# A change to a kernel

A Trainium2 kernel in raw Bass for eight cores. Each change is traced through the code before it is run; then its result is given, and at the end why.

## The inputs

From the reference program:

~~~python
kernel_name = 'mk_prb_d1_jaxref_2048_8f03e5'
def setup_inputs(seed: int = 0):
    np.random.seed(seed)
    _w = jnp.asarray
    def _L0_attn_setup():
        import jax, jax.numpy as jnp
        import numpy as np
        N_HEADS = 16
        D_HEAD = 128
        D_MODEL = 2048
        MAXLEN = 2048
        key = jax.random.key(seed)
        ks = jax.random.split(key, 9)
        b, t = (2, 2048)
        hd = N_HEADS * D_HEAD
        init = 0.02
        return {'x': jax.random.normal(ks[0], (b, t, D_MODEL), dtype=jnp.float32), 'Wq': jax.random.normal(ks[1], (D_MODEL, hd), dtype=jnp.float32) * init, 'bq': jnp.zeros((hd,), dtype=jnp.float32), 'Wk': jax.random.normal(ks[2], (D_MODEL, hd), dtype=jnp.float32) * init, 'bk': jnp.zeros((hd,), dtype=jnp.float32), 'Wv': jax.random.normal(ks[3], (D_MODEL, hd), dtype=jnp.float32) * init, 'bv': jnp.zeros((hd,), dtype=jnp.float32), 'Wo': jax.random.normal(ks[4], (hd, D_MODEL), dtype=jnp.float32) * init, 'bo': jnp.zeros((D_MODEL,), dtype=jnp.float32)}
    _L0_attn_in = _L0_attn_setup()
    def _L0_ffn_setup():
        import jax, jax.numpy as jnp
        import numpy as np
        GROUP_SIZE = 64
        def ternary_quant(w_fp32, g=GROUP_SIZE):
            w = w_fp32.astype(jnp.bfloat16)
            w_g = w.reshape(-1, g)
            scale = jnp.clip(jnp.mean(jnp.abs(w_g), axis=-1, keepdims=True), 1e-08, None)
            q = jnp.clip(jnp.round(w_g / scale), -1, 1)
            w_hat = (q * scale).reshape(w.shape)
            return w + jax.lax.stop_gradient(w_hat - w)
        def rms_norm(x):
            eps = jnp.finfo(x.dtype).eps.astype(jnp.float32)
            xf = x.astype(jnp.float32)
            inv = jax.lax.rsqrt(jnp.mean(xf * xf, axis=-1, keepdims=True) + eps)
            return (xf * inv).astype(x.dtype)
        key = jax.random.key(seed)
        k1, k2, k3 = jax.random.split(key, 3)
        B, S, D = (2, 2048, 2048)
        H = 4 * D
        x = jax.random.normal(k1, (B, S, D), dtype=jnp.float32).astype(jnp.bfloat16)
        w_gate_up = jax.random.normal(k2, (2 * H, D), dtype=jnp.float32) * 0.02
        w_proj = jax.random.normal(k3, (D, H), dtype=jnp.float32) * 0.02
        return {'x': x, 'w_gate_up': w_gate_up, 'w_proj': w_proj}
    _L0_ffn_in = _L0_ffn_setup()
    _d = {
        "L0_attn_x": _L0_attn_in["x"],
        "L0_attn_Wq": _L0_attn_in["Wq"],
        "L0_attn_bq": _L0_attn_in["bq"],
        "L0_attn_Wk": _L0_attn_in["Wk"],
        "L0_attn_bk": _L0_attn_in["bk"],
        "L0_attn_Wv": _L0_attn_in["Wv"],
        "L0_attn_bv": _L0_attn_in["bv"],
        "L0_attn_Wo": _L0_attn_in["Wo"],
        "L0_attn_bo": _L0_attn_in["bo"],
        "L0_ffn_w_gate_up": _L0_ffn_in["w_gate_up"],
        "L0_ffn_w_proj": _L0_ffn_in["w_proj"],
    }
    _x0 = _d["L0_attn_x"]
    _d["L0_attn_x"] = jax.random.normal(jax.random.fold_in(jax.random.key(seed), 1), (4, 2048, 2048), dtype=_x0.dtype)
    del _x0
    return _d
~~~

## The kernel

This version passes the check below. Parts that the changes do not touch are left out, as marked.

~~~python
import numpy as np
import ml_dtypes
import concourse.bass as bass
import concourse.mybir as mybir
from concourse.bass_utils import run_bass_kernel_spmd
BF = ml_dtypes.bfloat16
F32 = mybir.dt.float32
BF16 = mybir.dt.bfloat16
U32 = mybir.dt.uint32
AF = mybir.ActivationFunctionType
AL = mybir.AluOpType
AX = mybir.AxisListType
T = 2048
TQ = 1024
D = 2048
NH = 16
NC_ = 16
FFH = 8192
EPS_LN = 1e-5
EPS_RMS = float(np.finfo(np.float32).eps)
SCL = float(1.0 / np.float32(np.sqrt(np.float64(128))))
BIG = 1.0e30
NGU = 64
NDN = 32
NPR = NGU + NDN
# ... lines 26 to 29 left out
def pieces(i):
    n = 256 * (i + 1)
    return [n] if i < 4 else [1024, n - 1024]
# ... lines 33 to 49 left out
UNITS, FILLS = proj_units()
UNIT_AT = {u: n for n, u in enumerate(UNITS)}
def head_items(h):
    n = len(FILLS[h][1])
    return [x for x in (HEAD8 if n > 4 else HEAD4) if x[0] != "F" or x[1] < n]
def build_nc():
    nc = bass.Bass("TRN2", target_bir_lowering=False, dynamic_dma_scratch_size=8192)
    def din(name, shape, dt=F32):
        return nc.dram_tensor(name, shape, dt, kind="ExternalInput").ap()
    x_d = din("x_p", [16, 128, D])
    xt_d = din("x_t", [16, 128, TQ])
    wq_d = din("wq_p", [16, 128, D])
    wk_d = din("wk_p", [16, 128, D])
    wv_d = din("wv_p", [4, 128, 16 * 512])
    wo_d = din("wo_p", [16, 128, D])
    wf_d = din("wf_p", [NPR, 128, 4096])
    bias_d = din("bias_p", [128, 64])
    mask_d = din("mask_p", [128, 256])
    on4_d = din("on4", [128, 128], BF16)
    out_d = nc.dram_tensor("out", [16, 128, TQ], F32, kind="ExternalOutput").ap()
    acc_d = nc.dram_tensor("accd", [16, 128, TQ], F32, kind="Internal").ap()
    SB = nc.SBUF_PARTITION_SIZE_BYTES
    BASE = 8192 + 512
    KB = 1024
    def at(name, cols, dt, o):
        n = cols * (2 if dt == BF16 else 4)
        assert o >= BASE and o + n <= SB, (name, o, n)
        return nc.alloc_sbuf_tensor_at(name, [128, cols], dt, offset=o)
    o = BASE
    bias = at("bias", 64, F32, o); o += 256
    mask = at("mask", 256, F32, o); o += KB
    on4 = at("on4s", 128, BF16, o); o += 256
    onf = at("onf", 128, F32, o); o += 512
    bqs = at("bqs", 16, F32, o); o += 64
    st = [at("st%d" % i, 24, F32, o + 128 * i) for i in range(2)]; o += 256
    sm = [at("sm%d" % i, 8, F32, o + 32 * i) for i in range(4)]; o += 128
    C2 = o
    silu = [at("silu%d" % i, 512, F32, o + 2 * KB * i) for i in range(2)]; o += 4 * KB
    hsq = at("hsq", 512, F32, o); o += 2 * KB
    acc = at("acc", 1024, F32, o); o += 4 * KB
    gs = at("gs", 256, F32, o); o += KB
    ghi = at("ghi", 256, BF16, o); o += 512
    glo = at("glo", 256, BF16, o); o += 512
    sc = [at("sc%d" % i, 256, BF16, o + 512 * i) for i in range(2)]; o += KB
    RW = o
    w = [at("w%d" % i, 4096, BF16, RW + 8 * KB * i) for i in range(4)]
    a2 = at("a2", 4096, BF16, RW + 32 * KB)
    XO = RW + 40 * KB
    XT = [at("XT_own", 16 * TQ, BF16, XO)]
    HO = XO + 32 * KB
    assert HO + 128 * KB <= SB, (HO, SB)
    Hb = at("Hb", 64 * TQ, BF16, HO)
    V = [at("V%d" % i, 16 * 512, BF16, HO + 16 * KB * i) for i in range(2)]
    PTB = at("PTB", 16 * 512, BF16, HO + 32 * KB)
    WvB = at("WvB", 16 * 512, BF16, HO + 32 * KB)
    WvA = at("WvA", 16 * 512, BF16, HO + 48 * KB)
    XT.append(at("XT_oth", 16 * TQ, BF16, HO + 64 * KB))
    Qb = at("Qb", 16 * TQ, BF16, HO + 96 * KB)
    Xf = [at("Xf%d" % i, D, F32, HO + 96 * KB + 8 * KB * i) for i in range(3)]
    XN = [at("XN%d" % i, D, BF16, HO + 120 * KB + 4 * KB * i) for i in range(2)]
    KT = [at("KT%d" % i, T, BF16, C2 + 4 * KB * i) for i in range(2)]
    Ss = [at("Ss%d" % i, T, F32, RW + 8 * KB * i) for i in range(2)]
    Pb = [at("Pb%d" % i, T, BF16, RW + 16 * KB + 4 * KB * i) for i in range(2)]
    Wk = [at("Wk%d" % i, D, BF16, RW + 24 * KB + 4 * KB * i) for i in range(2)]
    PTA = at("PTA", 8 * 512, BF16, RW + 32 * KB)
    Wq = [at("Wq%d" % i, D, BF16, RW + 4 * KB * i) for i in range(6)]
    Wo = [at("Wo%d" % i, D, BF16, HO + 64 * KB + 4 * KB * i) for i in range(3)]
    xr = [at("xr%d" % i, TQ, F32, HO + 76 * KB + 4 * KB * i) for i in range(2)]
    ev = [at("ev%d" % i, TQ, F32, HO + 84 * KB + 4 * KB * i) for i in range(2)]
    inv = at("inv", TQ, F32, XO)
    act_ = [at("act%d" % i, TQ, F32, XO + 4 * KB * (1 + i)) for i in range(3)]
    ost = [at("ost%d" % i, TQ, F32, XO + 4 * KB * (4 + i)) for i in range(3)]
    PS = nc.alloc_psum_tensor("PS", [128, 4096], F32)
    def bank(n, lo=0, hi=512):
        return PS[:, n * 512 + lo:n * 512 + hi]
    names = ["cst", "misc", "dve", "x_ld0", "x_ld1", "x_ld2", "ln_var", "ln_std", "xn_done",
             "xt_st0", "xt_st1", "pu_mm", "pu_ev", "s_mm", "s_ev", "ex_done", "p_done",
             "pt_st0", "pt_st1", "pv_mm", "o_ev", "om_mm", "om_ev", "g_mm", "red", "hi_done",
             "lo_done", "sc_done", "abs_done", "qt_done", "pr_mm", "gu_mm", "silu_done", "h_done",
             "sq_done", "acc_done", "rms_mm", "rms_std", "inv_done", "dn_mm", "dn_ev",
             "wk_ld0", "wk_ld1", "wv2_ld", "wv3_ld"]
    names += ["wvA_ld%d" % i for i in range(4)] + ["wvB_ld%d" % i for i in range(4)]
    names += ["wq_ld%d" % i for i in range(6)] + ["wo_ld%d" % i for i in range(3)]
    names += ["xr_ld0", "xr_ld1", "ev_st0", "ev_st1"] + ["w_ld%d" % i for i in range(4)]
    names += ["ac_ld%d" % i for i in range(3)] + ["out_st%d" % i for i in range(3)]
    S = {n: nc.alloc_semaphore(n) for n in names}
    def w_stat(j, u, c):
        k = (u * 16 + c) * 128
        return w[j % 4][:, k:k + 128]
# ... lines 139 to 187 left out
    def pe_pv(e, h, half):
        g = h // 4
        n = 4 * h + 2 * (half + 1)
        e.wait_ge(S["pu_ev"], UNIT_AT[("V", g, 15)] + 1)
        e.wait_ge(S["pt_st0"], 16 * n)
        e.wait_ge(S["pt_st1"], 16 * n)
        if h:
            e.wait_ge(S["o_ev"], 2 * h - 1 + half)
        last = 7 if half == 0 else 15
        pt = PTB if half else PTA
        for j in range(last + 1):
            i0 = max(0, j // 2 - 4 * half)
            ii = e.matmul(bank(6 + half, i0 * 128, 512),
                          V[g % 2][:, j * 512 + (h % 4) * 128:j * 512 + (h % 4) * 128 + 128],
                          pt[:, j * 512 + i0 * 128:(j + 1) * 512],
                          start=(j == 0), stop=(j == last))
        ii.then_inc(S["pv_mm"], 1)
    def pe_gsum(e, j):
        e.wait_ge(S["hi_done"], j + 1)
        if j >= 2:
            e.wait_ge(S["sc_done"], j - 1)
        e.matmul(bank(6 + j % 2, 0, 256), on4[:, :], ghi[:, :], start=True, stop=False)
        e.wait_ge(S["lo_done"], j + 1)
        e.matmul(bank(6 + j % 2, 0, 256), on4[:, :], glo[:, :], start=False,
                 stop=True).then_inc(S["g_mm"], 1)
    def pe_oproj(e, dd, half, h0, h1):
        for h in range(h0, h1):
            ii = e.matmul(bank(2 * (dd % 3) + half), Wo[dd % 3][:, h * 128:(h + 1) * 128],
                          Qb[:, h * TQ + half * 512:h * TQ + half * 512 + 512],
                          start=(h == 0), stop=(h == 15))
        return ii
    def pe_prog(e):
        for n in range(FILLS[0][0]):
            pe_unit(e, n)
        for h in range(NH):
            for kind, i in head_items(h):
# ... lines 224 to 229 left out
                elif h:
                    pe_pv(e, h - 1, 1)
        e.wait_ge(S["o_ev"], 30)
        e.wait_ge(S["pu_ev"], len(UNITS))
        for dd in (2, 0, 1):
# ... lines 235 to 239 left out
        pe_pv(e, 15, 1)
        e.wait_ge(S["o_ev"], 32)
        for dd in range(16):
            if dd >= 3:
                e.wait_ge(S["wo_ld%d" % (dd % 3)], 16 * (dd // 3 + 1))
                e.wait_ge(S["om_ev"], 2 * (dd - 3) + 2)
            for half in range(2):
                pe_oproj(e, dd, half, 15 if dd < 3 else 0, 16).then_inc(S["om_mm"], 1)
            if dd == 8:
                pe_gsum(e, 0)
            if dd == 13:
                pe_gsum(e, 1)
        for j in range(NGU):
            e.wait_ge(S["qt_done"], j + 1)
            for half in range(2):
                n = 2 * j + half
                bk = 2 * ((n + 1) % 3)
                if n < 3:
                    e.wait_ge(S["om_ev"], 2 * 16 - 4 + 2 * n if n < 2 else 32)
                else:
                    e.wait_ge(S["h_done"], n - 2)
                for u in range(2):
                    for c in range(16):
                        k = c * TQ + half * 512
                        ii = e.matmul(bank(bk + u), w_stat(j, u, c), XT[0][:, k:k + 512],
                                      start=(c == 0), stop=(c == 15))
                ii.then_inc(S["gu_mm"], 1)
                if half == 0:
                    pe_gsum(e, j + 2)
        for dd in range(16):
            bk = 2 * ((dd + 2) % 3)
            if dd == 0:
                e.wait_ge(S["h_done"], 2 * NGU)
            elif dd >= 3:
                e.wait_ge(S["dn_ev"], 2 * (dd - 3) + 2)
            for q in range(2):
                j = NGU + 2 * dd + q
                e.wait_ge(S["qt_done"], j + 1)
                for u in range(2):
                    for c in range(16):
                        k = ((2 * q + u) * 16 + c)
                        for half in range(2):
                            ii = e.matmul(bank(bk + half), w_stat(j, u, c),
                                          Hb[:, k * TQ + half * 512:k * TQ + half * 512 + 512],
                                          start=(k == 0), stop=(k == 63))
                    if u == 0 and j + 2 < NPR:
                        pe_gsum(e, j + 2)
                ii.then_inc(S["dn_mm"], 1)
                if dd == 0 and q == 0:
                    e.wait_ge(S["acc_done"], 2 * NGU + 1)
                    for half in range(2):
                        ii = e.matmul(bank(2 * ((dd + 3) % 3) + half), onf[:, :],
                                      acc[:, half * 512:(half + 1) * 512], start=True, stop=True)
                    ii.then_inc(S["rms_mm"], 1)
                if dd == 0 and q == 1:
                    e.wait_ge(S["inv_done"], 1)
    def act_unit(e, n):
        kind, a, b = UNITS[n]
        bk = 4 + n % 2
        e.wait_ge(S["pu_mm"], n + 1)
        if kind == "V":
            if a >= 2 and b == 0:
                e.wait_ge(S["pv_mm"], 8 * (a - 1))
            ii = e.activation(V[a % 2][:, b * 512:(b + 1) * 512], bank(bk), AF.Copy)
        elif kind == "Q":
            dst = Qb[:, :].rearrange("p (h i c r) -> p h i c r", h=16, i=8, c=16)[:, b::2, :, a, :]
            src = bank(bk).rearrange("p (k r i) -> p k i r", k=8, r=8)
            ii = e.activation(dst, src, AF.Identity, bias=bqs[:, a:a + 1], scale=-SCL)
        else:
            dst = KT[a % 2][:, :].rearrange("p (k s x) -> p k s x", s=2, x=128)
            dst = dst[:, 4 * (b % 2):4 * (b % 2) + 4, b // 2, :]
            src = bank(bk).rearrange("p (k x) -> p k x", x=128)
            ii = e.activation(dst, src, AF.Identity, bias=bias[:, 16 + a:17 + a])
        ii.then_inc(S["pu_ev"], 1)
    def act_std(e, b):
        e.wait_ge(S["ln_var"], b + 1)
        e.activation(sm[b % 2][:, 3:4], sm[b % 2][:, 2:3], AF.Sqrt).then_inc(S["ln_std"], 1)
    def act_exp(e, n):
        h, i = n // 8, n % 8
        nk = 256 * (i + 1)
        e.wait_ge(S["s_ev"], 12 * h + PIECE0[i + 1])
        e.activation(Ss[n % 2][:, 0:nk], Ss[n % 2][:, 0:nk], AF.Exp, bias=sm[n % 2][:, 4:5],
                     scale=-1.0, accum_out=sm[n % 2][:, 5:6]).then_inc(S["ex_done"], 1)
    def act_o(e, h, half):
        e.wait_ge(S["pv_mm"], 2 * h + half + 1)
        e.activation(Qb[:, h * TQ + half * 512:h * TQ + half * 512 + 512], bank(6 + half),
                     AF.Identity, bias=bias[:, 32 + h:33 + h]).then_inc(S["o_ev"], 1)
    def act_abs(e, j):
        e.wait_ge(S["w_ld%d" % (j % 4)], 16 * (j // 4 + 1))
        if j:
            e.wait_ge(S["qt_done"], j)
        e.activation(a2[:, :], w[j % 4][:, :], AF.Abs, scale=2.0).then_inc(S["abs_done"], 1)
    def act_hi(e, j):
        e.wait_ge(S["red"], j + 1)
        if j:
            e.wait_ge(S["g_mm"], j)
        e.activation(ghi[:, :], gs[:, :], AF.Copy).then_inc(S["hi_done"], 1)
    def act_silu(e, n):
        bk = 2 * ((n + 1) % 3)
        e.wait_ge(S["gu_mm"], n + 1)
        if n >= 2:
            e.wait_ge(S["h_done"], n - 1)
        e.activation(silu[n % 2][:, :], bank(bk), AF.Silu).then_inc(S["silu_done"], 1)
    def act_sq(e, n):
        j, half = n // 2, n % 2
        e.wait_ge(S["h_done"], n + 1)
        if n:
            e.wait_ge(S["acc_done"], n + 1)
        e.activation(hsq[:, :], Hb[:, j * TQ + half * 512:j * TQ + half * 512 + 512],
                     AF.Square).then_inc(S["sq_done"], 1)
    def act_prog(e):
        e.wait_ge(S["cst"], 48)
        e.activation(bqs[:, :], bias[:, 0:16], AF.Copy, scale=-SCL).then_inc(S["misc"], 1)
        e.wait_ge(S["misc"], 1)
        for b in range(4):
            act_std(e, b)
        for b in range(16):
            act_unit(e, 2 * b)
            act_unit(e, 2 * b + 1)
            if b + 4 < 16:
                act_std(e, b + 4)
        for n in range(32, FILLS[0][0]):
            act_unit(e, n)
        for h in range(NH):
            for kind, i in head_items(h):
                if kind == "S":
                    act_exp(e, 8 * h + i)
                elif kind == "F":
                    act_unit(e, FILLS[h][0] + i)
                elif kind == "A":
                    act_o(e, h, 0)
                elif h:
                    act_o(e, h - 1, 1)
        act_o(e, 15, 1)
        act_abs(e, 0)
        act_hi(e, 0)
        act_abs(e, 1)
        act_hi(e, 1)
        for j in range(NGU):
            if j:
                act_silu(e, 2 * j - 1)
            act_hi(e, j + 2)
            if j:
                act_sq(e, 2 * j - 1)
            act_silu(e, 2 * j)
            act_abs(e, j + 2)
            act_sq(e, 2 * j)
        act_silu(e, 2 * NGU - 1)
        act_hi(e, NGU + 2)
        act_sq(e, 2 * NGU - 1)
        act_abs(e, NGU + 2)
        e.wait_ge(S["rms_mm"], 1)
        e.wait_ge(S["dve"], dve_at["eps"])
        for half in range(2):
            ii = e.activation(inv[:, half * 512:(half + 1) * 512], bank(half), AF.Sqrt,
                              bias=sm[2][:, 0:1], scale=1.0 / FFH)
        ii.then_inc(S["rms_std"], 1)
        for j in range(NGU + 3, NPR):
            act_hi(e, j)
            act_abs(e, j)
    chain = [0]
    dve_at = {}
    def own(e, ii):
        ii.then_inc(S["dve"], 1)
        chain[0] += 1
        e.wait_ge(S["dve"], chain[0])
    def dve_ln(e, b):
        xf, s, m = Xf[b % 3], st[b % 2], sm[b % 2]
        e.wait_ge(S["x_ld%d" % (b % 3)], 16 * (b // 3 + 1))
        for k in range(4):
            ii = e.bn_stats(s[:, 6 * k:6 * k + 6], xf[:, k * 512:(k + 1) * 512])
        own(e, ii)
        if b >= 2:
            e.wait_ge(S["xn_done"], b - 1)
        own(e, e.bn_aggr(m[:, 0:2], s[:, :]))
        e.tensor_scalar(m[:, 2:3], m[:, 1:2], EPS_LN, None, AL.add).then_inc(S["ln_var"], 1)
        e.wait_ge(S["ln_std"], b + 1)
        own(e, e.reciprocal(m[:, 6:7], m[:, 3:4]))
        if b >= 2:
            e.wait_ge(S["xt_st%d" % (b % 2)], 16 * (b // 2))
        e.tensor_scalar(XN[b % 2][:, :], xf[:, :], m[:, 0:1], m[:, 6:7], AL.subtract,
                        AL.mult).then_inc(S["xn_done"], 1)
    def dve_evict(e, n):
        h, i = n // 8, n % 8
        s, m = Ss[n % 2], sm[n % 2]
        nk = 256 * (i + 1)
        ps = pieces(i)
# ... lines 427 to 431 left out
        for k, c in enumerate(ps):
# ... lines 433 to 443 left out
            if lastp:
                own(e, ii)
                e.tensor_scalar(s[:, nk - 256:nk], s[:, nk - 256:nk], 1.0, start, AL.mult,
                                AL.min, accum_out=m[:, 4:5]).then_inc(S["s_ev"], 1)
            else:
                ii.then_inc(S["s_ev"], 1)
                e.wait_ge(S["s_ev"], p0 + k + 1)
            col += c
    def dve_norm(e, n):
        nk = 256 * (n % 8 + 1)
        m = sm[n % 2]
        e.wait_ge(S["ex_done"], n + 1)
        own(e, e.reciprocal(m[:, 3:4], m[:, 5:6]))
        if n >= 2:
            e.wait_ge(S["pt_st%d" % (n % 2)], 16 * (n // 2))
        e.tensor_scalar(Pb[n % 2][:, 0:nk], Ss[n % 2][:, 0:nk], m[:, 3:4], None,
                        AL.mult).then_inc(S["p_done"], 1)
    def dve_red(e, j):
        e.wait_ge(S["w_ld%d" % (j % 4)], 16 * (j // 4 + 1))
        if j:
            e.wait_ge(S["lo_done"], j)
            e.wait_ge(S["hi_done"], j)
        e.tensor_reduce(gs[:, :].rearrange("p (u m) -> p u m", u=2),
                        w[j % 4][:, :].rearrange("p (u c m) -> p u m c", u=2, c=16),
                        AX.X, AL.add, apply_absolute_value=True).then_inc(S["red"], 1)
    def dve_scale(e, j):
        e.wait_ge(S["g_mm"], j + 1)
        if j >= 2:
            e.wait_ge(S["qt_done"], j - 1)
        e.tensor_scalar(sc[j % 2][:, :], bank(6 + j % 2, 0, 256), 1.0 / 64, 1e-8, AL.mult,
                        AL.max).then_inc(S["sc_done"], 1)
    def dve_quant(e, j):
        e.wait_ge(S["sc_done"], j + 1)
        e.wait_ge(S["abs_done"], j + 1)
        a4 = a2[:, :].rearrange("p (u c m) -> p u c m", u=2, c=16)
        s4 = sc[j % 2][:, :].rearrange("p (u m) -> p u m", u=2).unsqueeze(2).broadcast_to(
            [128, 2, 16, 128])
        e.tensor_tensor(a4, a4, s4, AL.is_gt)
        for u in range(2):
            w3 = w[j % 4][:, u * 2048:(u + 1) * 2048].bitcast(U32).rearrange(
                "p (c m) -> p c m", c=16)
            s3 = sc[j % 2][:, u * 128:(u + 1) * 128].bitcast(U32).unsqueeze(1).broadcast_to([128, 16, 64])
            ii = e.scalar_tensor_tensor(w3, w3, 0x80008000, s3, AL.bitwise_and, AL.bitwise_or)
        own(e, ii)
        e.tensor_tensor(w[j % 4][:, :], w[j % 4][:, :], a2[:, :], AL.mult).then_inc(
            S["qt_done"], 1)
    def dve_h(e, n):
        j, half = n // 2, n % 2
        bk = 2 * ((n + 1) % 3)
        e.wait_ge(S["silu_done"], n + 1)
        if n == 16:
            e.wait_ge(S["ev_st0"], 16 * 8)
            e.wait_ge(S["ev_st1"], 16 * 8)
        e.tensor_tensor(Hb[:, j * TQ + half * 512:j * TQ + half * 512 + 512], silu[n % 2][:, :],
                        bank(bk + 1), AL.mult).then_inc(S["h_done"], 1)
    def dve_acc(e, n):
        half = n % 2
        e.wait_ge(S["sq_done"], n + 1)
        e.wait_ge(S["acc_done"], max(n, 1))
        a = acc[:, half * 512:(half + 1) * 512]
        e.tensor_tensor(a, a, hsq[:, :], AL.add).then_inc(S["acc_done"], 1)
    def dve_om(e, dd):
        for half in range(2):
            hs = slice(half * 512, (half + 1) * 512)
            e.wait_ge(S["om_mm"], 2 * dd + half + 1)
            if half == 0:
                e.wait_ge(S["xr_ld%d" % (dd % 2)], 16 * (dd // 2 + 1))
                if dd >= 2:
                    e.wait_ge(S["ev_st%d" % (dd % 2)], 16 * (dd // 2))
            e.scalar_tensor_tensor(ev[dd % 2][:, hs], bank(2 * (dd % 3) + half),
                                   bias[:, 48 + dd:49 + dd], xr[dd % 2][:, hs],
                                   AL.add, AL.add).then_inc(S["om_ev"], 1)
    def dve_out(e, dd):
        for half in range(2):
            hs = slice(half * 512, (half + 1) * 512)
            if half == 0:
                e.wait_ge(S["dn_mm"], 2 * dd + 2)
                e.wait_ge(S["inv_done"], 1)
                e.wait_ge(S["ac_ld%d" % (dd % 3)], 16 * (dd // 3 + 1))
                if dd >= 3:
                    e.wait_ge(S["out_st%d" % (dd % 3)], 16 * (dd // 3))
            own(e, e.tensor_tensor(ost[dd % 3][:, hs], bank(2 * ((dd + 2) % 3) + half), inv[:, hs],
                                   AL.mult))
            e.tensor_tensor(ost[dd % 3][:, hs], ost[dd % 3][:, hs], act_[dd % 3][:, hs],
                            AL.add).then_inc(S["dn_ev"], 1)
    def dve_prog(e):
        e.memset(onf[:, :], 1.0)
        own(e, e.memset(sm[2][:, 0:1], EPS_RMS))
        dve_at["eps"] = chain[0]
        e.wait_ge(S["cst"], 48)
        for b in range(16):
            dve_ln(e, b)
        for h in range(NH):
            for kind, i in head_items(h):
                if kind == "S":
                    n = 8 * h + i
                    dve_evict(e, n)
                    if n:
                        dve_norm(e, n - 1)
        dve_norm(e, 127)
        for dd in range(16):
            dve_om(e, dd)
            if dd == 4:
                e.memset(acc[:, :], 0.0).then_inc(S["acc_done"], 1)
                dve_red(e, 0)
            if dd == 8:
                dve_scale(e, 0)
                dve_quant(e, 0)
            if dd == 10:
                dve_red(e, 1)
            if dd == 13:
                dve_scale(e, 1)
        for j in range(NPR):
            if j + 2 < NPR:
                dve_red(e, j + 2)
            if 0 < j <= NGU:
                dve_h(e, 2 * j - 1)
            if j + 1 < NPR:
                dve_quant(e, j + 1)
            if 0 < j <= NGU:
                dve_acc(e, 2 * j - 1)
            if j + 2 < NPR:
                dve_scale(e, j + 2)
            if j < NGU:
                dve_h(e, 2 * j)
                dve_acc(e, 2 * j)
            if j == NGU:
                e.wait_ge(S["rms_std"], 1)
                e.reciprocal(inv[:, :], inv[:, :]).then_inc(S["inv_done"], 1)
            if j > NGU and (j - NGU) % 2 == 0:
                dve_out(e, (j - NGU) // 2 - 1)
        dve_out(e, 15)
    def pool_wk(e, h):
        if h >= 2:
            e.wait_ge(S["pu_mm"], UNIT_AT[("K", h - 2, 3)] + 1)
        e.dma_start(out=Wk[h % 2][:, :], in_=wk_d[h]).then_inc(S["wk_ld%d" % (h % 2)], 16)
    def pool_w(e, j):
        if j >= 4:
            e.wait_ge(S["gu_mm"] if j - 4 < NGU else S["dn_mm"],
                      2 * (j - 4) + 2 if j - 4 < NGU else j - 4 - NGU + 1)
        e.dma_start(out=w[j % 4][:, :].rearrange("p (u n) -> p u n", u=2),
                    in_=wf_d[j].rearrange("p (u n) -> p u n", u=2)).then_inc(
            S["w_ld%d" % (j % 4)], 16)
    def pool_lo(e, j):
        e.wait_ge(S["hi_done"], j + 1)
        if j:
            e.wait_ge(S["g_mm"], j)
        e.tensor_tensor(glo[:, :], gs[:, :], ghi[:, :], AL.subtract).then_inc(S["lo_done"], 1)
    def pool_wv(e, tile, g, q, sem):
        e.dma_start(out=tile[:, q * 2048:(q + 1) * 2048],
                    in_=wv_d[g][:, q * 2048:(q + 1) * 2048]).then_inc(S[sem], 16)
    def pool_prog(e):
# ... lines 596 to 618 left out
        for dd in range(3):
# ... lines 620 to 622 left out
        pool_w(e, 1)
        e.wait_ge(S["pt_st0"], 16 * 64)
        e.wait_ge(S["pt_st1"], 16 * 64)
        for dd in range(3, 16):
            e.wait_ge(S["om_mm"], 2 * (dd - 3) + 2)
            e.dma_start(out=Wo[dd % 3][:, :], in_=wo_d[dd]).then_inc(S["wo_ld%d" % (dd % 3)], 16)
            if dd == 8:
                pool_lo(e, 0)
                pool_w(e, 2)
            if dd == 13:
                pool_lo(e, 1)
                pool_w(e, 3)
        for j in range(NPR):
            if j >= 1 and j + 3 < NPR:
                pool_w(e, j + 3)
            if j + 2 < NPR:
                pool_lo(e, j + 2)
    def sp_prog(e):
        e.dma_start(out=bias[:, :], in_=bias_d).then_inc(S["cst"], 16)
        e.dma_start(out=mask[:, :], in_=mask_d).then_inc(S["cst"], 16)
        e.dma_start(out=on4[:, :], in_=on4_d).then_inc(S["cst"], 16)
        for b in range(3):
            e.dma_start(out=Xf[b][:, :], in_=x_d[b]).then_inc(S["x_ld%d" % b], 16)
        for b in range(16):
            e.wait_ge(S["xn_done"], b + 1)
            if b + 3 < 16:
                e.dma_start(out=Xf[b % 3][:, :], in_=x_d[b + 3]).then_inc(S["x_ld%d" % (b % 3)], 16)
            dst = XT[b % 2][:, :].rearrange("p (k s) -> p k s", k=16)
            e.dma_start(out=dst[:, :, (b // 2) * 128:(b // 2) * 128 + 128], in_=XN[b % 2][:, :],
                        transpose=True).then_inc(S["xt_st%d" % (b % 2)], 16)
        for n in range(128):
            h, i = n // 8, n % 8
            half, k = i // 4, i % 4
            nb = 2 * (i + 1)
            e.wait_ge(S["p_done"], n + 1)
            if h and k == 0:
                e.wait_ge(S["pv_mm"], 2 * h - 1 + half)
            pt = (PTB if half else PTA)[:, :].rearrange("p (j q) -> p j q", q=512)
            e.dma_start(out=pt[:, 0:nb, k * 128:(k + 1) * 128], in_=Pb[n % 2][:, 0:nb * 128],
                        transpose=True).then_inc(S["pt_st%d" % (n % 2)], 16)
            if n == 124:
                e.wait_ge(S["pu_mm"], len(UNITS))
                for dd in range(2):
                    e.dma_start(out=xr[dd][:, :], in_=xt_d[dd]).then_inc(S["xr_ld%d" % dd], 16)
        for dd in range(16):
            e.wait_ge(S["om_ev"], 2 * dd + 2)
            e.dma_start(out=acc_d[dd], in_=ev[dd % 2][:, :]).then_inc(S["ev_st%d" % (dd % 2)], 16)
            if dd + 2 < 16:
                e.dma_start(out=xr[dd % 2][:, :], in_=xt_d[dd + 2]).then_inc(
                    S["xr_ld%d" % (dd % 2)], 16)
        e.wait_ge(S["ev_st0"], 16 * 8)
        e.wait_ge(S["ev_st1"], 16 * 8)
        e.wait_ge(S["gu_mm"], 2 * NGU)
        for dd in range(3):
            e.dma_start(out=act_[dd][:, :], in_=acc_d[dd]).then_inc(S["ac_ld%d" % dd], 16)
        for dd in range(16):
            e.wait_ge(S["dn_ev"], 2 * dd + 2)
            e.dma_start(out=out_d[dd], in_=ost[dd % 3][:, :]).then_inc(S["out_st%d" % (dd % 3)], 16)
            if dd + 3 < 16:
                e.dma_start(out=act_[dd % 3][:, :], in_=acc_d[dd + 3]).then_inc(
                    S["ac_ld%d" % (dd % 3)], 16)
        e.wait_ge(S["out_st0"], 16 * 6)
        e.wait_ge(S["out_st1"], 16 * 5)
        e.wait_ge(S["out_st2"], 16 * 5)
    with nc.Block() as block:
        @block.vector
        def _(v):
            dve_prog(v)
        @block.tensor
        def _(t):
            pe_prog(t)
        @block.scalar
        def _(s):
            act_prog(s)
        @block.gpsimd
        def _(g):
            pool_prog(g)
        @block.sync
        def _(sy):
            sp_prog(sy)
    return nc
def offsets(half):
    c = np.arange(16).reshape(2, 8)
    c = c[::-1] if half else c
    return (16 * np.arange(8)[None, None, :] + c[:, :, None]).reshape(-1)
def host_prep(inputs):
    x = np.asarray(inputs["L0_attn_x"], np.float32)
    def rows(m):
        return np.asarray(m, np.float32).reshape(128, 16, -1)
    def tiles(m, order):
        t = m.reshape(128, 16, -1, 128)[:, :, order, :]
        return np.ascontiguousarray(t.transpose(2, 0, 1, 3)).reshape(len(order), 128, -1)
# ... lines 715 to 723 left out
    p = np.ascontiguousarray(p).reshape(32, 128, 4096)
    wf = np.concatenate([g, p], axis=0)
    bq = np.asarray(inputs["L0_attn_bq"], np.float32).reshape(16, 128)
    bk = np.asarray(inputs["L0_attn_bk"], np.float32).reshape(16, 128)
    bv = np.asarray(inputs["L0_attn_bv"], np.float32).reshape(16, 128)
    bo = np.asarray(inputs["L0_attn_bo"], np.float32).reshape(16, 128)
    on4 = np.kron(np.eye(32), np.ones((4, 4))).astype(BF)
    shared = {}
    for half in range(2):
        heads = [h + half if h % 2 == 0 else h - half for h in range(16)]
        chunks = [(c // 8 ^ half) * 8 + c % 8 for c in range(16)]
        off = offsets(half)
        later = off[None, :] > off[:, None]
        mask = np.zeros((128, 256), np.float32)
        mask[:, 0:128] = np.where(later, BIG, 0.0)
        mask[:, 128:256] = 0.0 if half else BIG
        v = tiles(wv, heads).reshape(4, 4, 128, 16, 128).transpose(0, 2, 3, 1, 4)
        own = np.concatenate([128 * (2 * i + half) + off for i in range(8)])
        blocks = np.concatenate([128 * h + off for h in heads])
        shared[half] = ({
            "wq_p": tiles(wq, chunks), "wk_p": tiles(wk, heads),
            "wv_p": np.ascontiguousarray(v).reshape(4, 128, -1),
            "wo_p": np.ascontiguousarray(wo[heads].transpose(2, 1, 0, 3)).reshape(16, 128, -1),
            "wf_p": wf, "mask_p": mask, "on4": on4,
            "bias_p": np.ascontiguousarray(
                np.concatenate([bq[chunks], bk[heads], bv[heads], bo], axis=0).T),
        }, own, blocks)
    maps, owns = [], []
    for core in range(8):
        b, half = core // 2, core % 2
        m, own, blocks = shared[half]
        xp = x[b][blocks].reshape(16, 128, 128, 16).transpose(0, 1, 3, 2)
        maps.append({**m, "x_p": np.ascontiguousarray(xp).reshape(16, 128, D),
                     "x_t": np.ascontiguousarray(x[b][own].T).reshape(16, 128, TQ)})
        owns.append(own)
    return maps, owns
def host_gather(results, owns):
    out = np.empty((4, T, D), dtype=np.float32)
    for core in range(8):
        out[core // 2][owns[core]] = np.asarray(results[core]["out"]).reshape(D, TQ).T
    return out
def kernel(**inputs):
    nc = build_nc()
    in_maps, owns = host_prep(inputs)
    res = run_bass_kernel_spmd(nc, in_maps, core_ids=list(range(8)))
    return host_gather(res.results, owns)
~~~

## The check

Each version is built for the chip and then run in the instruction-level simulator with its race detector on. The run must end, and the outputs must be finite and agree with the reference within bounds. A version can fail by a data race, a semaphore race, a deadlock, NaN or inf, wrong values, a read of memory that it has not written, or a refusal by the build. The simulator fills memory that was never written with NaN and refuses most reads of bytes that still belong to an earlier tile.

## Change 1, to the kernel above

~~~diff
--- before.py
+++ after.py
@@ -66,6 +66,7 @@
     bias_d = din("bias_p", [128, 64])
     mask_d = din("mask_p", [128, 256])
     on4_d = din("on4", [128, 128], BF16)
+    onh_d = din("onh", [128, 256], BF16)
     out_d = nc.dram_tensor("out", [16, 128, TQ], F32, kind="ExternalOutput").ap()
     acc_d = nc.dram_tensor("accd", [16, 128, TQ], F32, kind="Internal").ap()
     SB = nc.SBUF_PARTITION_SIZE_BYTES
@@ -79,21 +80,18 @@
     bias = at("bias", 64, F32, o); o += 256
     mask = at("mask", 256, F32, o); o += KB
     on4 = at("on4s", 128, BF16, o); o += 256
-    onf = at("onf", 128, F32, o); o += 512
+    onh = at("onhs", 256, BF16, o); o += 512
     bqs = at("bqs", 16, F32, o); o += 64
     st = [at("st%d" % i, 24, F32, o + 128 * i) for i in range(2)]; o += 256
     sm = [at("sm%d" % i, 8, F32, o + 32 * i) for i in range(4)]; o += 128
     C2 = o
-    silu = [at("silu%d" % i, 512, F32, o + 2 * KB * i) for i in range(2)]; o += 4 * KB
-    hsq = at("hsq", 512, F32, o); o += 2 * KB
-    acc = at("acc", 1024, F32, o); o += 4 * KB
-    gs = at("gs", 256, F32, o); o += KB
-    ghi = at("ghi", 256, BF16, o); o += 512
-    glo = at("glo", 256, BF16, o); o += 512
+    silu = [at("silu%d" % i, 512, BF16, o + KB * i) for i in range(2)]; o += 2 * KB
+    hsq = [at("hsq%d" % i, 512, BF16, o + KB * i) for i in range(2)]; o += 2 * KB
     sc = [at("sc%d" % i, 256, BF16, o + 512 * i) for i in range(2)]; o += KB
+    a2 = [at("a20", 4096, BF16, o)]; o += 8 * KB
     RW = o
     w = [at("w%d" % i, 4096, BF16, RW + 8 * KB * i) for i in range(4)]
-    a2 = at("a2", 4096, BF16, RW + 32 * KB)
+    a2.append(at("a21", 4096, BF16, RW + 32 * KB))
     XO = RW + 40 * KB
     XT = [at("XT_own", 16 * TQ, BF16, XO)]
     HO = XO + 32 * KB
@@ -124,9 +122,9 @@
         return PS[:, n * 512 + lo:n * 512 + hi]
     names = ["cst", "misc", "dve", "x_ld0", "x_ld1", "x_ld2", "ln_var", "ln_std", "xn_done",
              "xt_st0", "xt_st1", "pu_mm", "pu_ev", "s_mm", "s_ev", "ex_done", "p_done",
-             "pt_st0", "pt_st1", "pv_mm", "o_ev", "om_mm", "om_ev", "g_mm", "red", "hi_done",
-             "lo_done", "sc_done", "abs_done", "qt_done", "pr_mm", "gu_mm", "silu_done", "h_done",
-             "sq_done", "acc_done", "rms_mm", "rms_std", "inv_done", "dn_mm", "dn_ev",
+             "pt_st0", "pt_st1", "pv_mm", "o_ev", "om_mm", "om_ev", "g_mm",
+             "sc_done", "abs_done", "qt_done", "gu_mm", "silu_done", "h_done",
+             "sq_done", "rms_mm", "rms_std", "inv_done", "inv_cp", "dn_mm", "dn_ev",
              "wk_ld0", "wk_ld1", "wv2_ld", "wv3_ld"]
     names += ["wvA_ld%d" % i for i in range(4)] + ["wvB_ld%d" % i for i in range(4)]
     names += ["wq_ld%d" % i for i in range(6)] + ["wo_ld%d" % i for i in range(3)]
@@ -203,13 +201,18 @@
                           start=(j == 0), stop=(j == last))
         ii.then_inc(S["pv_mm"], 1)
     def pe_gsum(e, j):
-        e.wait_ge(S["hi_done"], j + 1)
+        e.wait_ge(S["abs_done"], j + 1)
         if j >= 2:
             e.wait_ge(S["sc_done"], j - 1)
-        e.matmul(bank(6 + j % 2, 0, 256), on4[:, :], ghi[:, :], start=True, stop=False)
-        e.wait_ge(S["lo_done"], j + 1)
-        e.matmul(bank(6 + j % 2, 0, 256), on4[:, :], glo[:, :], start=False,
-                 stop=True).then_inc(S["g_mm"], 1)
+        mov = a2[j % 2][:, :].rearrange("p (u c m) -> p u c m", u=2, c=16)
+        for c in range(16):
+            ii = e.matmul(bank(6, 256 * (j % 2), 256 * (j % 2) + 256), on4[:, :], mov[:, :, c, :],
+                          start=(c == 0), stop=(c == 15))
+        ii.then_inc(S["g_mm"], 1)
+    def pe_rms(e, n):
+        e.wait_ge(S["sq_done"], n + 1)
+        e.matmul(bank(7), onh[:, (n % 2) * 128:(n % 2) * 128 + 128], hsq[n % 2][:, :],
+                 start=(n == 0), stop=(n == 2 * NGU - 1)).then_inc(S["rms_mm"], 1)
     def pe_oproj(e, dd, half, h0, h1):
         for h in range(h0, h1):
             ii = e.matmul(bank(2 * (dd % 3) + half), Wo[dd % 3][:, h * 128:(h + 1) * 128],
@@ -266,6 +269,9 @@
                 ii.then_inc(S["gu_mm"], 1)
                 if half == 0:
                     pe_gsum(e, j + 2)
+                    if j:
+                        pe_rms(e, n - 2)
+                        pe_rms(e, n - 1)
         for dd in range(16):
             bk = 2 * ((dd + 2) % 3)
             if dd == 0:
@@ -286,13 +292,8 @@
                         pe_gsum(e, j + 2)
                 ii.then_inc(S["dn_mm"], 1)
                 if dd == 0 and q == 0:
-                    e.wait_ge(S["acc_done"], 2 * NGU + 1)
-                    for half in range(2):
-                        ii = e.matmul(bank(2 * ((dd + 3) % 3) + half), onf[:, :],
-                                      acc[:, half * 512:(half + 1) * 512], start=True, stop=True)
-                    ii.then_inc(S["rms_mm"], 1)
-                if dd == 0 and q == 1:
-                    e.wait_ge(S["inv_done"], 1)
+                    pe_rms(e, 2 * NGU - 2)
+                    pe_rms(e, 2 * NGU - 1)
     def act_unit(e, n):
         kind, a, b = UNITS[n]
         bk = 4 + n % 2
@@ -326,14 +327,11 @@
                      AF.Identity, bias=bias[:, 32 + h:33 + h]).then_inc(S["o_ev"], 1)
     def act_abs(e, j):
         e.wait_ge(S["w_ld%d" % (j % 4)], 16 * (j // 4 + 1))
-        if j:
-            e.wait_ge(S["qt_done"], j)
-        e.activation(a2[:, :], w[j % 4][:, :], AF.Abs, scale=2.0).then_inc(S["abs_done"], 1)
-    def act_hi(e, j):
-        e.wait_ge(S["red"], j + 1)
-        if j:
-            e.wait_ge(S["g_mm"], j)
-        e.activation(ghi[:, :], gs[:, :], AF.Copy).then_inc(S["hi_done"], 1)
+        if j >= 2:
+            e.wait_ge(S["qt_done"], j - 1)
+            e.wait_ge(S["g_mm"], j - 1)
+        e.activation(a2[j % 2][:, :], w[j % 4][:, :], AF.Abs, scale=2.0).then_inc(
+            S["abs_done"], 1)
     def act_silu(e, n):
         bk = 2 * ((n + 1) % 3)
         e.wait_ge(S["gu_mm"], n + 1)
@@ -343,12 +341,12 @@
     def act_sq(e, n):
         j, half = n // 2, n % 2
         e.wait_ge(S["h_done"], n + 1)
-        if n:
-            e.wait_ge(S["acc_done"], n + 1)
-        e.activation(hsq[:, :], Hb[:, j * TQ + half * 512:j * TQ + half * 512 + 512],
+        if n >= 2:
+            e.wait_ge(S["rms_mm"], n - 1)
+        e.activation(hsq[n % 2][:, :], Hb[:, j * TQ + half * 512:j * TQ + half * 512 + 512],
                      AF.Square).then_inc(S["sq_done"], 1)
     def act_prog(e):
-        e.wait_ge(S["cst"], 48)
+        e.wait_ge(S["cst"], 64)
         e.activation(bqs[:, :], bias[:, 0:16], AF.Copy, scale=-SCL).then_inc(S["misc"], 1)
         e.wait_ge(S["misc"], 1)
         for b in range(4):
@@ -372,30 +370,26 @@
                     act_o(e, h - 1, 1)
         act_o(e, 15, 1)
         act_abs(e, 0)
-        act_hi(e, 0)
         act_abs(e, 1)
-        act_hi(e, 1)
         for j in range(NGU):
             if j:
                 act_silu(e, 2 * j - 1)
-            act_hi(e, j + 2)
+            act_abs(e, j + 2)
             if j:
                 act_sq(e, 2 * j - 1)
             act_silu(e, 2 * j)
-            act_abs(e, j + 2)
             act_sq(e, 2 * j)
         act_silu(e, 2 * NGU - 1)
-        act_hi(e, NGU + 2)
+        act_abs(e, NGU + 2)
         act_sq(e, 2 * NGU - 1)
-        act_abs(e, NGU + 2)
-        e.wait_ge(S["rms_mm"], 1)
+        e.wait_ge(S["rms_mm"], 2 * NGU)
         e.wait_ge(S["dve"], dve_at["eps"])
         for half in range(2):
-            ii = e.activation(inv[:, half * 512:(half + 1) * 512], bank(half), AF.Sqrt,
-                              bias=sm[2][:, 0:1], scale=1.0 / FFH)
+            ps = slice(64 * half, 64 * half + 64)
+            ii = e.activation(inv[ps, half * 512:half * 512 + 512], PS[ps, 7 * 512:8 * 512],
+                              AF.Sqrt, bias=sm[2][ps, 0:1], scale=1.0 / FFH)
         ii.then_inc(S["rms_std"], 1)
         for j in range(NGU + 3, NPR):
-            act_hi(e, j)
             act_abs(e, j)
     chain = [0]
     dve_at = {}
@@ -458,24 +452,16 @@
             e.wait_ge(S["pt_st%d" % (n % 2)], 16 * (n // 2))
         e.tensor_scalar(Pb[n % 2][:, 0:nk], Ss[n % 2][:, 0:nk], m[:, 3:4], None,
                         AL.mult).then_inc(S["p_done"], 1)
-    def dve_red(e, j):
-        e.wait_ge(S["w_ld%d" % (j % 4)], 16 * (j // 4 + 1))
-        if j:
-            e.wait_ge(S["lo_done"], j)
-            e.wait_ge(S["hi_done"], j)
-        e.tensor_reduce(gs[:, :].rearrange("p (u m) -> p u m", u=2),
-                        w[j % 4][:, :].rearrange("p (u c m) -> p u m c", u=2, c=16),
-                        AX.X, AL.add, apply_absolute_value=True).then_inc(S["red"], 1)
     def dve_scale(e, j):
         e.wait_ge(S["g_mm"], j + 1)
         if j >= 2:
             e.wait_ge(S["qt_done"], j - 1)
-        e.tensor_scalar(sc[j % 2][:, :], bank(6 + j % 2, 0, 256), 1.0 / 64, 1e-8, AL.mult,
-                        AL.max).then_inc(S["sc_done"], 1)
+        e.tensor_scalar(sc[j % 2][:, :], bank(6, 256 * (j % 2), 256 * (j % 2) + 256), 1.0 / 128,
+                        1e-8, AL.mult, AL.max).then_inc(S["sc_done"], 1)
     def dve_quant(e, j):
         e.wait_ge(S["sc_done"], j + 1)
         e.wait_ge(S["abs_done"], j + 1)
-        a4 = a2[:, :].rearrange("p (u c m) -> p u c m", u=2, c=16)
+        a4 = a2[j % 2][:, :].rearrange("p (u c m) -> p u c m", u=2, c=16)
         s4 = sc[j % 2][:, :].rearrange("p (u m) -> p u m", u=2).unsqueeze(2).broadcast_to(
             [128, 2, 16, 128])
         e.tensor_tensor(a4, a4, s4, AL.is_gt)
@@ -485,7 +471,7 @@
             s3 = sc[j % 2][:, u * 128:(u + 1) * 128].bitcast(U32).unsqueeze(1).broadcast_to([128, 16, 64])
             ii = e.scalar_tensor_tensor(w3, w3, 0x80008000, s3, AL.bitwise_and, AL.bitwise_or)
         own(e, ii)
-        e.tensor_tensor(w[j % 4][:, :], w[j % 4][:, :], a2[:, :], AL.mult).then_inc(
+        e.tensor_tensor(w[j % 4][:, :], w[j % 4][:, :], a2[j % 2][:, :], AL.mult).then_inc(
             S["qt_done"], 1)
     def dve_h(e, n):
         j, half = n // 2, n % 2
@@ -496,12 +482,6 @@
             e.wait_ge(S["ev_st1"], 16 * 8)
         e.tensor_tensor(Hb[:, j * TQ + half * 512:j * TQ + half * 512 + 512], silu[n % 2][:, :],
                         bank(bk + 1), AL.mult).then_inc(S["h_done"], 1)
-    def dve_acc(e, n):
-        half = n % 2
-        e.wait_ge(S["sq_done"], n + 1)
-        e.wait_ge(S["acc_done"], max(n, 1))
-        a = acc[:, half * 512:(half + 1) * 512]
-        e.tensor_tensor(a, a, hsq[:, :], AL.add).then_inc(S["acc_done"], 1)
     def dve_om(e, dd):
         for half in range(2):
             hs = slice(half * 512, (half + 1) * 512)
@@ -518,7 +498,7 @@
             hs = slice(half * 512, (half + 1) * 512)
             if half == 0:
                 e.wait_ge(S["dn_mm"], 2 * dd + 2)
-                e.wait_ge(S["inv_done"], 1)
+                e.wait_ge(S["inv_cp"], 32)
                 e.wait_ge(S["ac_ld%d" % (dd % 3)], 16 * (dd // 3 + 1))
                 if dd >= 3:
                     e.wait_ge(S["out_st%d" % (dd % 3)], 16 * (dd // 3))
@@ -527,10 +507,9 @@
             e.tensor_tensor(ost[dd % 3][:, hs], ost[dd % 3][:, hs], act_[dd % 3][:, hs],
                             AL.add).then_inc(S["dn_ev"], 1)
     def dve_prog(e):
-        e.memset(onf[:, :], 1.0)
         own(e, e.memset(sm[2][:, 0:1], EPS_RMS))
         dve_at["eps"] = chain[0]
-        e.wait_ge(S["cst"], 48)
+        e.wait_ge(S["cst"], 64)
         for b in range(16):
             dve_ln(e, b)
         for h in range(NH):
@@ -543,33 +522,26 @@
         dve_norm(e, 127)
         for dd in range(16):
             dve_om(e, dd)
-            if dd == 4:
-                e.memset(acc[:, :], 0.0).then_inc(S["acc_done"], 1)
-                dve_red(e, 0)
-            if dd == 8:
+            if dd == 9:
                 dve_scale(e, 0)
                 dve_quant(e, 0)
-            if dd == 10:
-                dve_red(e, 1)
-            if dd == 13:
+            if dd == 14:
                 dve_scale(e, 1)
         for j in range(NPR):
-            if j + 2 < NPR:
-                dve_red(e, j + 2)
             if 0 < j <= NGU:
                 dve_h(e, 2 * j - 1)
             if j + 1 < NPR:
                 dve_quant(e, j + 1)
-            if 0 < j <= NGU:
-                dve_acc(e, 2 * j - 1)
+            if j < NGU:
+                dve_h(e, 2 * j)
+            if j == NGU:
+                e.wait_ge(S["rms_std"], 1)
+                for half in range(2):
+                    hv = inv[64 * half:64 * half + 64, half * 512:half * 512 + 512]
+                    ii = e.reciprocal(hv, hv)
+                ii.then_inc(S["inv_done"], 1)
             if j + 2 < NPR:
                 dve_scale(e, j + 2)
-            if j < NGU:
-                dve_h(e, 2 * j)
-                dve_acc(e, 2 * j)
-            if j == NGU:
-                e.wait_ge(S["rms_std"], 1)
-                e.reciprocal(inv[:, :], inv[:, :]).then_inc(S["inv_done"], 1)
             if j > NGU and (j - NGU) % 2 == 0:
                 dve_out(e, (j - NGU) // 2 - 1)
         dve_out(e, 15)
@@ -584,11 +556,6 @@
         e.dma_start(out=w[j % 4][:, :].rearrange("p (u n) -> p u n", u=2),
                     in_=wf_d[j].rearrange("p (u n) -> p u n", u=2)).then_inc(
             S["w_ld%d" % (j % 4)], 16)
-    def pool_lo(e, j):
-        e.wait_ge(S["hi_done"], j + 1)
-        if j:
-            e.wait_ge(S["g_mm"], j)
-        e.tensor_tensor(glo[:, :], gs[:, :], ghi[:, :], AL.subtract).then_inc(S["lo_done"], 1)
     def pool_wv(e, tile, g, q, sem):
         e.dma_start(out=tile[:, q * 2048:(q + 1) * 2048],
                     in_=wv_d[g][:, q * 2048:(q + 1) * 2048]).then_inc(S[sem], 16)
@@ -627,20 +594,17 @@
             e.wait_ge(S["om_mm"], 2 * (dd - 3) + 2)
             e.dma_start(out=Wo[dd % 3][:, :], in_=wo_d[dd]).then_inc(S["wo_ld%d" % (dd % 3)], 16)
             if dd == 8:
-                pool_lo(e, 0)
                 pool_w(e, 2)
             if dd == 13:
-                pool_lo(e, 1)
                 pool_w(e, 3)
         for j in range(NPR):
             if j >= 1 and j + 3 < NPR:
                 pool_w(e, j + 3)
-            if j + 2 < NPR:
-                pool_lo(e, j + 2)
     def sp_prog(e):
         e.dma_start(out=bias[:, :], in_=bias_d).then_inc(S["cst"], 16)
         e.dma_start(out=mask[:, :], in_=mask_d).then_inc(S["cst"], 16)
         e.dma_start(out=on4[:, :], in_=on4_d).then_inc(S["cst"], 16)
+        e.dma_start(out=onh[:, :], in_=onh_d).then_inc(S["cst"], 16)
         for b in range(3):
             e.dma_start(out=Xf[b][:, :], in_=x_d[b]).then_inc(S["x_ld%d" % b], 16)
         for b in range(16):
@@ -673,6 +637,11 @@
         e.wait_ge(S["ev_st0"], 16 * 8)
         e.wait_ge(S["ev_st1"], 16 * 8)
         e.wait_ge(S["gu_mm"], 2 * NGU)
+        e.wait_ge(S["inv_done"], 1)
+        for half in range(2):
+            ps, po = slice(64 * half, 64 * half + 64), slice(64 - 64 * half, 128 - 64 * half)
+            hs = slice(half * 512, half * 512 + 512)
+            e.dma_start(out=inv[po, hs], in_=inv[ps, hs]).then_inc(S["inv_cp"], 16)
         for dd in range(3):
             e.dma_start(out=act_[dd][:, :], in_=acc_d[dd]).then_inc(S["ac_ld%d" % dd], 16)
         for dd in range(16):
@@ -728,6 +697,9 @@
     bv = np.asarray(inputs["L0_attn_bv"], np.float32).reshape(16, 128)
     bo = np.asarray(inputs["L0_attn_bo"], np.float32).reshape(16, 128)
     on4 = np.kron(np.eye(32), np.ones((4, 4))).astype(BF)
+    onh = np.zeros((128, 256), BF)
+    onh[:, 0:64] = 1
+    onh[:, 192:256] = 1
     shared = {}
     for half in range(2):
         heads = [h + half if h % 2 == 0 else h - half for h in range(16)]
@@ -744,7 +716,7 @@
             "wq_p": tiles(wq, chunks), "wk_p": tiles(wk, heads),
             "wv_p": np.ascontiguousarray(v).reshape(4, 128, -1),
             "wo_p": np.ascontiguousarray(wo[heads].transpose(2, 1, 0, 3)).reshape(16, 128, -1),
-            "wf_p": wf, "mask_p": mask, "on4": on4,
+            "wf_p": wf, "mask_p": mask, "on4": on4, "onh": onh,
             "bias_p": np.ascontiguousarray(
                 np.concatenate([bq[chunks], bk[heads], bv[heads], bo], axis=0).T),
         }, own, blocks)
~~~

### Trace

1. The diff in order:
   - `onh_d`/`onh`: a new [128,256] BF16 constant in the 512 bytes of `onf`.
   - C2 area: `silu` becomes BF16, `hsq` becomes two BF16 buffers, `acc`/`gs`/`ghi`/`glo` go, and `a2` becomes two buffers.
   - Semaphores: `red`, `hi_done`, `lo_done`, `acc_done`, `pr_mm` go; `inv_cp` arrives.
   - `pe_gsum`: 16 matmuls over `a2`, into one half of bank 6.
   - `pe_rms`: accumulates over 128 trips in bank 7.
   - ACT: `act_hi` is removed, `act_abs` and `act_sq` get new waits, and Sqrt runs on 64 partitions per half.
   - DVE: `dve_red` and `dve_acc` are removed, and `dve_scale` moves.
   - Pool: `pool_lo` is removed.
   - SP: loads `onh` and copies `inv` across partitions.
   - Host: `onh` has ones in columns 0:64 and 192:256.

2. Space. Old C2: 4+2+4+1+0.5+0.5+1 = 13 KB. New: 2+2+1+8 = 13 KB. RW and everything above it stay in place.

3. Does `a2[0]`, at C2+5..13 KB, overwrite live `KT1` (C2+4..8 KB)? `act_abs(0)` follows `act_o(e, 15, 1)`, which waits `pv_mm` 32, the last PV. The PE reaches it after all logits. `a2[1]` over `PTA` closes by the same wait. `sc` and `hsq` come later still.

4. Constants. Four DMAs raise `cst` to 64; ACT and DVE wait 64. The PE reads `on4` behind `abs_done` and `onh` behind `sq_done`, both from ACT after its `cst` wait. No printed wait keeps the intermediate value 48.

5. Group-sum values. `a2` is 2|w| in bf16, exact; the 16 products add in fp32 and `1.0 / 128` replaces `1.0 / 64`. The moving view `mov[:, :, c, :]` is [128,2,128], 256 columns, and the output has 256 columns. It is a bf16 SBUF operand with partitions in dim 0 and one bank of output. Whether the builder wants matching ranks is not printed; counts agree.

6. `a2` reuse. `act_abs(j)` waits `qt_done` j-1 and `g_mm` j-1, so both readers of j-2 are done. In-place `is_gt` in `dve_quant(j)` follows scale j, which waited `g_mm` j+1. For j=2 both values are 1; for j=95 both are 94. Closed.

7. RMS. Even n gives ones in 0:64, so partitions 0..63 take half 0; odd n gives partitions 64..127 half 1. The other half adds zeros. `start` is only at n=0 and bank 7 has no other group by then: `pe_prog` waits `o_ev` 32. `hsq[n%2]` reuse waits `rms_mm` n-1, so square n-2 is consumed. The final `rms_mm` 128 comes before Sqrt. Bank 7 is clean.

8. `inv`. Sqrt and reciprocal fill [0:64, 0:512] and [64:128, 512:1024]. SP waits `inv_done`, copies each block to the missing partitions, and `inv_cp` 32 needs both DMAs complete. `inv` overlies XT, whose reads ended before `rms_mm` 128. The removed PE wait for `inv_done` guarded bank 0, no longer used for RMS.

9. Deadlock? Middle trip j=10: the PE runs n=20, then `gsum(12)`, needing `abs_done` 13 and `sc_done` 11. ACT issues `silu(19)`, then `abs(12)`, needing `qt_done` 11 and `g_mm` 11, both earlier. `sq(19)` needs `rms_mm` 18, supplied in PE trip 9. `sq(20)` needs `rms_mm` 19, supplied by `pe_rms(18)` in trip 10, whose square is older. DVE `h(20)` needs `silu(20)`, then `scale(12)` needs `g_mm` 13. No cycle. At the boundary, ACT takes `abs(66)` before the `rms_mm` 128 wait, `gsum(66)` can run, and `scale(66)` follows the reciprocal. No cycle there either.

10. Bank 6: does a PE write meet a DVE read? The old banks alternated, `6 + j % 2`; now both parities sit in bank 6. `if j >= 2: e.wait_ge(S["sc_done"], j - 1)` covers only scale j-2. Scale j-1 reads the other 256 columns of the same bank and quadrants. The Trainium skill's PSUM page says a TensorE write and a VectorE read in one bank and quadrant collide even at disjoint columns, and asks for guarding by bank.

11. Is it ordered indirectly? For gsum(1), PE dd=13 first waited `om_ev` 22, which follows `scale(0)` at DVE dd=9. Closed there.
    For gsum(2), the PE waits `om_ev` 28 and `qt_done` 1, while `scale(1)` comes after `dve_om(14)`, `om_ev` 30. `abs(2)` needs `qt_done` 1 and `g_mm` 1, and `sc_done` 1 is scale 0. Nothing orders it.
    For gsum(12), the nearest DVE events waited on are `qt_done` 11 (`quant(10)`) and, through ACT's earlier `sq(18)`, `h_done` 19. DVE trip 9 runs `quant(10)`, `h(18)`, then `scale(11)`. The last wait stops one instruction short of that scale. Nothing orders them.

12. Would they overlap in practice? Between `qt_done` 11 and `gsum(12)` the PE runs 32 matmuls of 512 columns, several microseconds, while DVE has one `dve_h` and the 256-column scale. Usually separated by time, but only by time. The data columns differ, and a `start` clears bits rather than data while the other half's group is finished, so values alone would not suffer.

13. Weighing. Values, reuse, copies and progress close. What remains is `gsum(j)` against `scale(j-1)` in bank 6, first at gsum(2) with scale(1): an unordered bank conflict if ordering is judged per bank. A byte-wise judgement, or one of actual overlap, would let it through. The forecast is a race on bank 6, held with moderate confidence.

Verdict before the run: it fails with a data race (chance of passing: 45 in 100).

### Result

The version failed with a data race.

~~~text
PsumBankConflict: PSUM bank conflict (core 0): PE WRITE(PS) and the earlier DVE READ(PS) both use PSUM bank 6, partitions 0-31, and nothing orders them: the earlier instruction is DVE instruction #837 and engine PE is only synchronized with DVE instructions through #834.
Prior Instruction I-2013 : DVE TensorScalarPtr out=[dt.bfloat16@sc1_59_set:[[256, 128], [1, 256]]] in=[dt.float32@PS_set+3328:[[4096, 128], [1, 256]], 0.0078125, 0.00000001] op0=AluOpType.mult reverse0=False op1=AluOpType.max reverse1=False apply_transpose=False is_tensor_scalar_addr=False is_scalar_tensor_tensor=False is_tensor_tensor_scan=False negate_second_output=False  update:S[sc_done]++1
Current Instruction I-7860 :  PE Matmult out=[dt.float32@PS_set+3072:[[4096, 128], [1, 256]]] in=[dt.bfloat16@a20_60_set:[[4096, 128], [2048, 2], [1, 128]], dt.bfloat16@on4s_45_set:[[128, 128], [1, 128]]] start_tensor_calc=True stop_tensor_calc=False tile_size=(128, 128) tile_position=(0, 0) 
~~~

## Trying a fix

Steps 10 and 11 found it. The read at `PS_set+3328` into `sc1` is `scale(1)`, DVE #837; the write at 3072 is `gsum(2)`, whose waits reach only #834. `pe_gsum(j)` must wait for `sc_done` j, in both halves of bank 6.

~~~diff
--- before.py
+++ after.py
@@ -203,6 +203,6 @@
     def pe_gsum(e, j):
         e.wait_ge(S["abs_done"], j + 1)
-        if j >= 2:
-            e.wait_ge(S["sc_done"], j - 1)
+        if j:
+            e.wait_ge(S["sc_done"], j)
         mov = a2[j % 2][:, :].rearrange("p (u c m) -> p u c m", u=2, c=16)
         for c in range(16):
~~~

Count j needs `scale(j-1)`, so every earlier read of bank 6 ends before `gsum(j)` starts. The risk is a cycle. `scale(1)` needs only output-projection work and `gsum(1)`; later, `scale(j-1)` stands in DVE trip j-3, before PE trip j-2. At the boundary, `scale(66)` follows `rms_std`, fed by `pe_rms(127)`, which precedes `gsum(67)`. No space changes. A hidden second fault, in the bank 7 sum or the `inv` copies, remains the main doubt. Chance of passing: 88 in 100.

The patched version passed the check.

The run confirms that one wait closes the fault and that no second fault stops the check; the patched version was not run on a chip. The patch cures the fault and keeps the whole change. It gives up the overlap of `gsum(j)` with `scale(j-1)`. The forecast's "`scale(1)` needs only output-projection work and `gsum(1)`" omits `quant(0)`, earlier on DVE at dd 9, which waits `abs_done` 1; no cycle results.

## Why change 1 failed

The Trainium skill's PSUM page gives the rule: a TensorE write and a VectorE read must be ordered per bank and quadrant, whatever the columns. Before the change, `bank(6 + j % 2, 0, 256)` gave the two parities different banks, so a wait on the last read of the writer's own parity was enough.

On a chip an actual overlap would raise the collision error and mostly return wrong data to the reader, disjoint columns included; whether these two overlap in time was not run.

The trace in hindsight. The forecast before the first run was right, by the true cause. Steps 10 and 11 decided it; recounted, both hold, and so does `gsum(1)` behind `om_ev` 22.

Step 12 is false in "so values alone would not suffer": the PSUM page measured colliding reads at disjoint columns returning wrong data. Its "Usually separated by time" was an estimate.

The result settles step 13's doubt: the check judges by bank and by ordering. The patched version retains the `mov[:, :, c, :]` operand of step 5, so the build accepts it. Step 3's logits order rests on left-out lines. Step 8's "bank 0" is short: the old RMS matmuls, at `bank(2 * ((dd + 3) % 3) + half)` with dd 0, wrote banks 0 and 1; its conclusion stands, since neither is used for RMS now.

To carry over. When two alternating PSUM buffers are folded from two banks into halves of one, recount each reuse wait: the write must be ordered, by its own wait or by an earlier one, after the latest access by another engine anywhere in the bank and the quadrants it writes, not only after the last read of its own columns.
